# A change to a kernel

A Trainium2 kernel in raw Bass. Each change is traced through the code before it is run; then its result is given, and at the end why.

## The inputs

From the reference program:

~~~python
kernel_name = 'mk_early_fusion_d2_tok_img768_r4_841083'
~~~

The reference program's inputs, by name, type and shape:

~~~text
x: float32 [64, 3, 64, 64]
txt: float32 [64, 32, 192]
L0_tok_conv_w: float32 [192, 3, 16, 16]
L0_tok_conv_b: float32 [192]
L0_tok_pos_table: float32 [1024, 192]
L0_attn_ln1_w: float32 [192]
L0_attn_ln1_b: float32 [192]
L0_attn_ln2_w: float32 [192]
L0_attn_ln2_b: float32 [192]
L0_attn_decay: float32 [192]
L0_attn_first: float32 [192]
L0_attn_Wk_a: float32 [192, 192]
L0_attn_Wv_a: float32 [192, 192]
L0_attn_Wr_a: float32 [192, 192]
L0_attn_Wo_a: float32 [192, 192]
L0_attn_Wk_f: float32 [768, 192]
L0_attn_Wv_f: float32 [192, 768]
L0_attn_Wr_f: float32 [192, 192]
L0_ffn_w_fc: float32 [768, 192]
L0_ffn_b_fc: float32 [768]
L0_ffn_w_proj: float32 [192, 768]
L0_ffn_b_proj: float32 [192]
L0_ffn_alpha_e: float32 [3]
L0_ffn_alpha_r: float32 [3]
L1_attn_w_in: float32 [576, 192]
L1_attn_w_out: float32 [192, 192]
L1_ffn_router_w: float32 [8, 192]
L1_ffn_w1: float32 [8, 512, 192]
L1_ffn_w2: float32 [8, 192, 512]
~~~

## The kernel

This version passes the check below. Parts that the changes do not touch are left out, as marked.

~~~python
from contextlib import ExitStack
import numpy as np
import concourse.bass as bass
from concourse import mybir
F32 = mybir.dt.float32
BF16 = mybir.dt.bfloat16
U32 = mybir.dt.uint32
I32 = mybir.dt.int32
ALU = mybir.AluOpType
ACT = mybir.ActivationFunctionType
AX = mybir.AxisListType
RMAX = bass.bass_isa.ReduceOp.max
# ... lines 13 to 21 left out
HID = 768
HCH = HID // P
# ... lines 24 to 91 left out
        PS = ctx.enter_context(nc.psum_tensor("PS", [P, 8, 512], F32))
# ... lines 93 to 135 left out
def mix_and_expand(nc, straight, passed, a, sem, sb_, PS, H, ident, identb, ones, neghalf, win, wmax, SC, LAST, LA, Q, K, V,
                   XT, MX, wf):
    scope = ExitStack()
    with scope:
# ... lines 140 to 159 left out
        wvf = sb("wvf", [P, HCH, C])
# ... lines 161 to 163 left out
        w1 = sb("w1", [P, HCH, C])
        alpha = sb("alpha", [P, 2, 3])
        aij = sb("aij", [P, 3, 3])
        hmask = sb("hmask", [P, HCH, 9])
        gc = sb("gc", [P, 3, HCH])
        gp_ = sb("gp_", [P, HCH, 9])
        cut = sb("cut", [P, 1])
        bfc = sb("bfc", [P, HCH])
# ... lines 172 to 194 left out
        kf = sb("kf", [P, HCH, GT])
        gl = sb("gl", [P, HCH, GT])
# ... lines 197 to 237 left out
        s = {n: sem("p1_" + n) for n in (
# ... lines 239 to 242 left out
            "relu", "gatemm", "gate", "down", "ff", "h1", "x2b", "upf", "gelu", "downf", "h2", "w0_ready", "w1_ready", "wmaxes",
# ... lines 244 to 257 left out
        with nc.Block() as block:
# ... lines 259 to 370 left out
                    if i == EARLY:
                        last_inverses(1, slice(0, 3 * EARLY))
                inverse(FFN, "var3", "rstd3", END)
                last_inverses(2, three(EARLY))
                last_inverses(3, three(END))
            @block.tensor
            def _(pe):
                def turn(src, dst, turned):
                    for c in range(2):
                        for j in range(3):
                            mm = pe.transpose(dst[0:HC, c, j * P:(j + 1) * P], src[:, j, c * HC:(c + 1) * HC],
                                              ident[:, :])
                    mm.then_inc(s[turned], 1)
                def embed(g):
                    pe.wait_ge(s["second" if g == 1 else "first"], 16 if g <= 1 else g * 16)
                    for k in range(KC):
                        mm = pe.matmul(embedding(g), patch(g)[:, k, :], cw[:, k, :],
                                       start=k == 0, stop=k == KC - 1, skip_group_check=True)
                    mm.then_inc(s["embedded"], 1)
                def part(w, ps):
                    r = rows(ps)
                    for c in range(2):
                        pe.matmul(r[:, 0:GB, 0:T], wkvr[:, c, w, 0:P], hT[:, c, :], start=c == 0, stop=c == 1)
                    for half in range(2):
                        tok = slice(half * GT // 2, (half + 1) * GT // 2)
                        for c in range(2):
                            mm = pe.matmul(r[64 * half:64 * half + 64, GB:ROWS, 0:T], wkvr[:, c, w, P:C],
                                           hT[:, c, tok], start=c == 0, stop=c == 1)
                    mm.then_inc(s["kvr"], 1)
                def first_turn(g):
                    pe.wait_ge(s["norm1"], g * 3 + 3)
                    if 0 <= g - 2:
                        pe.wait_ge(s["relu0"], (g - 2) * HCH + 2)
                    turn(hn, first_slot(g), "turned1")
                def keys_values_receptance(g):
                    pe.wait_ge(s["hT"], g * 4 + 4)
                    if g >= 2:
                        pe.wait_ge(s["relu0"], (g - 1) * HCH)
                    part(0, slot(K_SLOT))
                    if g >= 2:
                        pe.wait_ge(s["gate"], g - 1)
                    part(1, slot(V_SLOT))
                    part(2, slot(R_SLOT))
                def attention(g):
                    pe.wait_ge(s["y"], g * 2 + 2)
                    if g == 0:
                        pe.wait_ge(s["mix_w"], 64)
                    for j, (Y, r0, nr) in enumerate(((YP, 0, 8), (YX, 0, 4), (YX, 4, 4))):
                        Y = Y[:, :, :]
                        up = Y[:, r0:r0 + nr, :].rearrange("p r t -> p (r t)")
                        low = Y[:, GB:ROWS, :].rearrange("p r t -> p (r t)")
                        o = slot(ATTN)[:, j // 2, (j % 2) * 256:(j % 2) * 256 + C]
                        pe.matmul(o, up, wo[:, 0, :], start=True, stop=False,
                                  skip_group_check=True)
                        if j == 0:
                            for q in (0, 64):
                                mm = pe.matmul(o[q:q + 64, :], low[q:q + 64, :], wo[q:q + 64, 1, :],
                                               start=False, stop=True, skip_group_check=True)
                        else:
                            q = 64 * (j - 1)
                            mm = pe.matmul(o, low[q:q + 64, :], wo[q:q + 64, 1, :],
                                           start=False, stop=True, skip_group_check=True)
                    mm.then_inc(s["attn"], 1)
                def ffn_turn(g):
                    pe.wait_ge(s["norm3"], g * 3 + 3)
                    turn(hx, slot(ffn_slot(g)), "turned3")
                def ffn_up(g):
                    pe.wait_ge(s["xf"], g * 2 + 2)
                    if g == 0:
                        pe.wait_ge(s["w0_ready"], 3)
                    if g < EARLY:
                        pe.wait_ge(s["r_in"], g + 3)
                        pe.wait_ge(s["v_in"], (g + 3) * 2)
                    elif g == EARLY:
                        pe.wait_ge(s["gate"], NG)
                    for m in range(HCH):
                        if g == EARLY and m == 4:
                            pe.wait_ge(s["h1"], NG)
                        for c in range(2):
                            mm = pe.matmul(slot(opened(g)[m // 2])[:, m % 2, 0:GT], w0[:, c, m * P:(m + 1) * P],
# ... lines 451 to 466 stand in the diff
                    turn(hx, slot(MIX_TURN), "turned2")
                def mix_up(g):
                    pe.wait_ge(s["hT2"], g * 2 + 2)
                    if g == 0:
                        pe.wait_ge(s["r_in"], 2)
                    if g == END:
                        pe.wait_ge(s["qk_in"], 4)
                    for m in range(HCH):
                        if g == END and m == 2:
                            pe.wait_ge(s["xf"], EARLY * 2 + 2)
                        for c in range(2):
                            mm = pe.matmul(slot(UP[m // 2])[:, m % 2, 0:GT], wkf[:, c, m * P:(m + 1) * P],
                                           hT2[:, c, :], start=c == 0, stop=c == 1)
                        mm.then_inc(s["up"], 1)
                    if g == 0:
                        pe.wait_ge(s["v_in"], 4)
                        pe.wait_ge(s["late"], 16 * NL)
                    elif g == END:
                        pe.wait_ge(s["v4_in"], 1)
                    else:
                        pe.wait_ge(s["h2"], g)
                    for j in range(3):
                        for c in range(2):
                            mm = pe.matmul(slot(GATE)[:, j // 2, (j % 2) * 256:(j % 2) * 256 + C],
# ... lines 491 to 502 stand in the diff
                    if g == 0:
                        pe.wait_ge(s["relu0"], EARLY * HCH + HCH)
                    elif g == 1:
                        pe.wait_ge(s["gelu"], END * HCH + 4)
                    else:
                        pe.wait_ge(s["xg"], g * 4)
                    for c in range(2):
                        for j in range(3):
                            mm = pe.transpose(slot(last_slot(g))[0:HC, c, j * P:(j + 1) * P],
                                              hg[:, g % 2, j, c * HC:(c + 1) * HC], ident[:, :])
                    mm.then_inc(s["turned4"], 1)
                def queries_keys(g, k):
                    pe.wait_ge(s["xg"], g * 4 + 4)
                    if g == 0 and k == 0:
                        pe.wait_ge(s["h1"], END)
                    if g >= 2:
                        pe.wait_ge(s["qk_in"], g * 4 - 2 + 2 * k)
                    for h in range(2):
                        m = 2 * k + h
                        for c in range(2):
                            mm = pe.matmul(slot(QK_SLOTS[k])[0:HC, h, 0:GT], win[:, c, m * HC:(m + 1) * HC],
                                           XT[:, c, g * GT:(g + 1) * GT],
                                           start=c == 0, stop=c == 1)
                        mm.then_inc(s["qk"], 1)
                def last_values(g):
                    if g == 0:
                        pe.wait_ge(s["gate"], END)
                    elif g == 1:
                        pe.wait_ge(s["h2"], NG)
                    else:
                        pe.wait_ge(s["v4_in"], g)
                    for q in range(4):
                        for c in range(2):
                            mm = pe.matmul(slot(V4_SLOT)[0:HC, q // 2, (q % 2) * 256:(q % 2) * 256 + C],
                                           XT[:, c, g * GT + 2 * q * T:g * GT + 2 * (q + 1) * T],
                                           win[:, c, 2 * C:3 * C], start=c == 0, stop=c == 1)
                    mm.then_inc(s["v4"], 1)
                pe.wait_ge(s["conv_w"], 16)
                embed(0)
                embed(1)
                pe.wait_ge(s["consts"], 12)
                first_turn(0)
                pe.wait_ge(s["kvr_w"], 32)
                for i in range(-1, END):
                    keys_values_receptance(i + 1)
                    if 0 <= i and i + 2 < NG:
                        pe.wait_ge(s["k_in"], (i + 2) * 2)
                        embed(i + 2)
                    if 1 <= i:
                        ffn_turn(i - 1)
                    if 0 <= i:
                        if i + 2 == NG:
                            pe.wait_ge(s["k_in"], NG * 2)
                        attention(i)
                    if 1 <= i:
                        ffn_up(i - 1)
                    if 0 <= i:
                        mix_turn(i)
                    if 1 <= i:
                        ffn_down(i - 1)
                    if 0 <= i:
                        mix_up(i)
                    if i + 2 < NG:
                        first_turn(i + 2)
                    if 0 <= i:
                        mix_down(i)
                attention(END)
                last_turn(0)
                queries_keys(0, 0)
                queries_keys(0, 1)
                mix_turn(END)
                last_values(0)
                pe.wait_ge(s["qk_in"], 2)
                ffn_turn(EARLY)
                mix_up(END)
                mix_down(END)
                ffn_up(EARLY)
                ffn_turn(END)
                ffn_down(EARLY)
                ffn_up(END)
# ... lines 583 to 591 left out
            def _(act):
# ... lines 593 to 656 left out
                def gelus(g):
                    for m in range(HCH):
                        act.wait_ge(s["upf"], g * HCH + m + 1)
                        act.activation(gl[:, m, :], slot(opened(g)[m // 2])[:, m % 2, 0:GT], ACT.Gelu_apprx_tanh,
                                       bias=bfc[:, m:m + 1]).then_inc(s["gelu"], 1)
                def relu_squared(g):
                    for m in range(HCH):
                        act.wait_ge(s["up"], g * HCH + m + 1)
                        act.activation(kf[:, m, :], slot(UP[m // 2])[:, m % 2, 0:GT], ACT.Relu
                                       ).then_inc(s["relu0"], 1)
                        act.wait_ge(s["relu0"], g * HCH + m + 1)
                        act.activation(kf[:, m, :], kf[:, m, :], ACT.Square).then_inc(s["relu"], 1)
# ... lines 669 to 744 left out
            def _(v):
# ... lines 746 to 888 left out
                def choice_factors():
# ... lines 890 to 898 left out
                    one(v.tensor_tensor(gp_[:, :, :], hmask[:, :, :],
                                        bcast(aij[:, :, :].rearrange("p i j -> p (i j)"), HCH, 1), ALU.mult))
# ... lines 901 to 909 left out
                def choice_weights_in():
# ... lines 911 to 914 left out
                    for i, (e0, e1) in enumerate(((0, 96), (96, 144), (144, 192))):
                        for m in range(HCH):
# ... lines 917 to 1015 left out
def attend(nc, straight, early, a, sem, sb_, PS, SC, ident, identb, ones, Q, K, V, XT, MX, LA, wf, wout, Qi, KMX, CX):
    scope = ExitStack()
    with scope:
# ... lines 1019 to 1053 left out
        with nc.Block() as block:
# ... lines 1055 to 1072 left out
            def _(pe):
                def scores(turn):
# ... lines 1075 to 1083 left out
                    for slot in range(2):
                        for e in range(2):
                            b = 4 * n + 2 * slot + e
                            tok = slice(b * T, b * T + T)
                            for c in range(2):
                                for j in range(3):
                                    r = slice(32 * j, 32 * j + 32)
                                    col = slot * 4 * T + c * 2 * T
                                    mm = pe.matmul(PS[64 * e:64 * e + T, 3 * (n % 2) + j, col:col + 2 * T].rearrange(
                                        "p (o t) -> p o t", o=2), Qi[r, c, tok], KM[r, :, c, tok],
                                        start=True, stop=True, skip_group_check=True)
                    mm.then_inc(s["scores"], 1)
                def move(r):
# ... lines 1097 to 1100 left out
                    for e in range(2):
                        for o in range(2):
# ... lines 1103 to 1105 left out
                            mm = pe.matmul(dst, perm[:, e, o, :], src, start=True, stop=True, skip_group_check=True)
# ... lines 1107 to 1122 left out
                def products(n):
# ... lines 1124 to 1126 left out
                    for slot in range(2):
                        pe.wait_ge(s["at"], 2 * n + slot + 1)
                        for e in range(2):
                            b = 4 * n + 2 * slot + e
                            for c in range(2):
                                for j in range(3):
                                    k = 2 * j + c
                                    mm = pe.matmul(PS[32 * j:32 * j + 32, 4 + 2 * (g % 2) + c, b % GB * T:b % GB * T + T],
                                                   Vbd[:, b, 32 * (3 * c + j):32 * (3 * c + j) + 32],
                                                   AT[:, 2 * (n % 2) + slot, k * PP + 64 * e:k * PP + 64 * e + T],
                                                   start=True, stop=True, skip_group_check=True)
# ... lines 1138 to 1517 left out
def route(nc, straight, passed, a, sem, sb_, PS, H, ident, neghalf, W1, W2, PR, ONE, imp, blocks, X_rows):
    scope = ExitStack()
    with scope:
# ... lines 1521 to 1562 left out
        with nc.Block() as block:
# ... lines 1564 to 1599 left out
            def _(pe):
# ... lines 1601 to 1609 left out
                def logits(g):
                    pe.wait_ge(s["xs"], g * 2 + 2)
                    for j in range(3):
                        for c in range(2):
                            t = g * 3 + j
                            mm = pe.matmul(PS[:, 4 + t // HALF, t * NE:(t + 1) * NE], xs[:, g % 2, c, j * P:(j + 1) * P],
                                           rw[:, c, :], start=c == 0, stop=c == 1, skip_group_check=True)
# ... lines 1617 to 1802 left out
def experts(nc, straight, passed, sem, sb_, PS, ident, W1, W2, PR, ONE, imp, GK, blocks, X_rows, Y_rows, H, out):
    scope = ExitStack()
    with scope:
# ... lines 1806 to 1829 left out
        with nc.Block() as block:
# ... lines 1831 to 1863 left out
            def _(pe):
# ... lines 1865 to 1869 left out
                def up(b, par):
# ... lines 1871 to 1876 left out
                    for m in range(2):
                        for half in range(2):
                            k = 2 * half + m
                            pe.matmul(out(k), Wb[:, par, k * P:(k + 1) * P], xT[:, par, 1 - half, :],
                                      start=True, stop=False, skip_group_check=True)
                        for half in range(2):
                            r = slice(64 * half, 64 * half + 64)
                            mm = pe.matmul(out(2 * half + m), Wb[r, par, ID + m * P:ID + (m + 1) * P],
                                           xT[r, par, half, :], start=False, stop=True, skip_group_check=True)
# ... lines 1886 to 1972 left out
def _layouts(np_, i):
# ... lines 1974 to 1988 left out
    t["Wv_f"] = i["L0_attn_Wv_f"].T.reshape(HCH, P, C).transpose(1, 0, 2)
    t["w_fc"] = fold(i["L0_ffn_w_fc"])
    t["w_proj"] = i["L0_ffn_w_proj"].T.reshape(HCH, P, C).transpose(1, 0, 2)
# ... lines 1992 to 1996 left out
    t["b_fc"] = i["L0_ffn_b_fc"].reshape(HCH, P).T
    t["b_proj"] = i["L0_ffn_b_proj"].reshape(1, C)
    widths = np_.array([r * e for e in EMBEDS for r in RATIOS])
    t["hmask"] = (np_.arange(HID).reshape(HCH, P).T[:, :, None] < widths).astype(np_.float32)
# ... lines 2001 to 2031 left out
~~~

## The check

Each version is built for the chip and then run in the instruction-level simulator with its race detector on. The run must end, and the outputs must be finite and agree with the reference within bounds. A version can fail by a data race, a semaphore race, a deadlock, NaN or inf, wrong values, a read of memory that it has not written, or a refusal by the build. The simulator fills memory that was never written with NaN and refuses most reads of bytes that still belong to an earlier tile.

## Change 1, to the kernel above

~~~diff
--- before.py
+++ after.py
@@ -451,16 +451,16 @@
                                            xf[:, c, :], start=c == 0, stop=c == 1)
                         mm.then_inc(s["upf"], 1)
                 def ffn_down(g):
-                    pe.wait_ge(s["gelu"], g * HCH + HCH)
                     if g == 0:
                         pe.wait_ge(s["w1_ready"], 3 * HCH)
                     if g == END:
                         pe.wait_ge(s["h2"], END)
-                    for j in range(3):
-                        for m in range(HCH):
+                    for m in range(HCH):
+                        pe.wait_ge(s["gelu"], g * HCH + m + 1)
+                        for j in range(3):
                             mm = pe.matmul(slot(CLOSE)[:, j // 2, (j % 2) * 256:(j % 2) * 256 + C],
                                            gl[:, m, j * P:(j + 1) * P], w1[:, m, :],
-                                           start=m == 0, stop=m == HCH - 1)
+                                           start=m == 0 and j != 1, stop=m == HCH - 1, skip_group_check=True)
                     mm.then_inc(s["downf"], 1)
                 def mix_turn(g):
                     pe.wait_ge(s["norm2"], g * 3 + 3)
@@ -491,12 +491,12 @@
                                            hT2[:, c, j * P:(j + 1) * P], wrf[:, c, :], start=c == 0, stop=c == 1)
                     mm.then_inc(s["gatemm"], 1)
                 def mix_down(g):
-                    pe.wait_ge(s["relu"], g * HCH + HCH)
-                    for j in range(3):
-                        for m in range(HCH):
+                    for m in range(HCH):
+                        pe.wait_ge(s["relu"], g * HCH + m + 1)
+                        for j in range(3):
                             mm = pe.matmul(slot(DOWN)[:, j // 2, (j % 2) * 256:(j % 2) * 256 + C],
                                            kf[:, m, j * P:(j + 1) * P], wvf[:, m, :],
-                                           start=m == 0, stop=m == HCH - 1)
+                                           start=m == 0 and j != 1, stop=m == HCH - 1, skip_group_check=True)
                     mm.then_inc(s["down"], 1)
                 def last_turn(g):
                     pe.wait_ge(s["norm4"], g * 3 + 3)
~~~

### Trace

1. Diff order.
   - `ffn_down`: the single wait `gelu >= g*HCH+HCH` goes. In its place is `gelu >= g*HCH+m+1` inside the m loop.
   - `ffn_down` loops: m becomes the outer loop and j the inner. Output is `slot(CLOSE)`, operands are `gl` and `w1`.
   - `ffn_down` flags: `start` becomes `m == 0 and j != 1`, and `skip_group_check=True` is added.
   - `mix_down`: the same three edits with `relu`, `kf`, `wvf` and `slot(DOWN)`.

2. Accumulation flags. HID = 768 and P = 128, so HCH = 6. The output index is `[:, j // 2, (j % 2) * 256 : ... + C]`: j=0 is in the first bank from column 0, j=1 in the first bank from column 256, j=2 in the second bank from column 0. Does interleaving three open groups lose a partial sum? At m=0, j=0 starts and clears the whole first bank's written bits on all four quadrants (128 output partitions). j=1 has no start, finds its bits clear and overwrites. j=2 starts alone in the other bank. At m=1..5 every group adds, and no later start clears anything. The Trainium skill's PSUM page gives exactly this idiom: `first_mm` only on the first matmul in the bank and quadrants, with disjoint columns for the groups. With C at most 256 the columns are disjoint, so the flags give correct sums.

3. Semaphore counts. `gelus` adds 1 to `gelu` per m after writing `gl[:, m, :]`. PE reads `gl[:, m]` after `g*6+m+1`: for g=0 that is 1, 4 at m=3, 6 at m=5. `relu_squared` adds 1 to `relu` after the Square of `kf[:, m]`, and PE waits for the same numbers. Each printed increment comes from the one ACT queue in order. SBUF operands are therefore ready, values are met once each, and no cycle is formed by weaker waits. `w1_ready` and `h2` at END still precede every matmul.

4. What else did the removed full wait order? It also put every ACT read of the up-projection PSUM before the down matmuls. Is `slot(DOWN)` or `slot(CLOSE)` one of the slots ACT reads? The slot constants are left out, so they have to come from printed waits.

5. Slot count. PS is `[P, 8, 512]` F32, eight 2 KiB banks. A slot is indexed by `m % 2`, so it has two banks, giving four slots. `mix_up` writes m=0..5 into `UP[m // 2]` with no relu wait between, so UP must be three different slots. It then writes `slot(GATE)`, again with no relu wait, so GATE is the fourth. UP and GATE together fill PSUM, and DOWN must therefore equal GATE or a member of UP.

6. DOWN against GATE. `mix_up(0)` waits `v_in >= 4` just before writing GATE, and `keys_values_receptance` waits `gate >= g-1` just before `part(1, slot(V_SLOT))`; this points to V_SLOT being GATE. If DOWN were also there, V would overwrite the down result of the preceding `mix_down`, and a wait on its consumer (`h1`) would be needed; none stands there. In `ffn_up(EARLY)` the `gate >= NG` wait comes first and `h1 >= NG` only at m=4, so these guard different slots. DOWN is then one of the UP slots.

7. Which one? `first_turn(i+2)` waits `relu0 >= i*6+2`, the two reads of `UP[0]`, and runs before `mix_down(i)`; its transposes wait there to be copied into hT, with no hT wait before `mix_down`. So DOWN is not that slot, which leaves `UP[1]` (m=2,3) or `UP[2]` (m=4,5). Either choice suffices below.

8. First trip, i=0, g=0. PE order is `mix_up(0)`, `first_turn(2)` if NG allows, `mix_down(0)`. The first turn has waited for `relu0 >= 2` at most. At m=0 `mix_down` waits `relu >= 1`: ACT has done Relu and Square of m=0. PE then issues j=0,1,2 into both banks of DOWN. ACT still has to execute `act.activation(kf[:, m, :], slot(UP[m // 2])[:, m % 2, 0:GT], ACT.Relu)` for m=2..5, including both m values held in DOWN. Nothing printed places those reads before the PE writes. The old wait `relu >= 6` did so, and it has gone. The two engines meet on the same bank and quadrants, and the up data is overwritten before use. The same page lists such a meeting as a PSUM collision.

9. Does a later wait rescue it? Waiting for `relu >= 2..6` at m=1..5 comes after the first write, so no. A middle trip g repeats the numbers offset by g*6. At END, `mix_up(END)` directly precedes `mix_down(END)`, with no relu wait in between.

10. `ffn_down`. `mix_up(g)` waits `h2 >= g` before GATE alone, so CLOSE is the GATE slot, which is V_SLOT. `ffn_up` for g < EARLY waits `r_in` and `v_in` for the slots it opens, so V_SLOT is among `opened(g)`. Whichever index it has, that slot holds two m values, and `gelu >= g*6+1` leaves at least one of them unread when m=0 starts writing. The same unordered pair arises here, later in time.

11. Weighing. Flags, counts and SBUF reads close. The certain fault is PE writing DOWN at m=0 while ACT's Relu reads of m=2..5 in the same slot are unordered, met first in `mix_down(0)`, with `ffn_down` next. Wrong values would follow from the overwritten activations, but the race detector sees the unordered access first. The slot numbers are inferred rather than printed, which leaves a small doubt. The forecast is a data race.

Verdict before the run: it fails with a data race (chance of passing: 5 in 100).

### Result

The version failed with a data race.

~~~text
PsumBankConflict: PSUM bank conflict (core 0): PE WRITE(PS) and the earlier Activation READ(PS) both use PSUM bank 6, partitions 0-31, and nothing orders them: the earlier instruction is Activation instruction #48 and engine PE is only synchronized with Activation instructions through #46.
Prior Instruction I-1731 : ACT Activation wait:S[p1_up]>=3 out=[dt.float32@kf_set+768:[[2304, 128], [1, 384]]] in=[dt.float32@PS_set+3072:[[4096, 128], [1, 384]], 0, 1, 0] func=ActivationFunctionType.Relu  update:S[p1_relu0]++1
Current Instruction I-408 :  PE Matmult wait:S[p1_relu]>=1 out=[dt.float32@PS_set+3072:[[4096, 128], [1, 192]]] in=[dt.float32@wvf_set:[[1152, 128], [1, 192]], dt.float32@kf_set:[[2304, 128], [1, 128]]] start_tensor_calc=True stop_tensor_calc=False tile_size=(128, 128) tile_position=(0, 0) 
~~~

## Trying a fix

Step 8 found this fault. The message's `relu>=1` matmul writes bank 6 at `PS` offset 3072; ACT's `kf` offset 768 marks m=2, so `DOWN` is `UP[1]`. The repair needs `relu0` through m=3, plus a guard for step 10's likely `CLOSE` overlap.

~~~diff
--- before.py
+++ after.py
@@ -456,4 +456,6 @@
                     if g == END:
                         pe.wait_ge(s["h2"], END)
+                    else:
+                        pe.wait_ge(s["gelu"], g * HCH + HCH)
                     for m in range(HCH):
                         pe.wait_ge(s["gelu"], g * HCH + m + 1)
@@ -492,4 +494,5 @@
                     mm.then_inc(s["gatemm"], 1)
                 def mix_down(g):
+                    pe.wait_ge(s["relu0"], g * HCH + 4)
                     for m in range(HCH):
                         pe.wait_ge(s["relu"], g * HCH + m + 1)
~~~

Four Relu reads empty both banks of `UP[1]` before the first down write, while the loops and flags stay changed. Before END, `ffn_down` waits for all six Gelu reads, because the index of `CLOSE` in `opened(g)` is not printed. At END no such wait is added: `ffn_up(END)` runs before the `h2 >= END` wait, so its slots likely exclude `CLOSE`. That inference is the main risk. The awaited increments need no later PE work, so no deadlock is expected. Chance of passing: 88 in 100.

The patched version passed the check.

The run confirms that ordering `DOWN` after `relu0` of m=3 closes the reported conflict; the patched version was not run on a chip. `mix_down` is cured and keeps part of its overlap: its first matmul no longer starts after the first chunk alone, but after the Relu of m=3. In `ffn_down` the full `gelu` wait before END orders more than the fault is shown to need and gives up the early start there. That hunk, and its absence at END, rest on left-out slot numbers, and no run tested the hunk alone.

## Why change 1 failed

The deciding rule, from the Trainium skill's PSUM page and from the check, is that two engines need ordering per bank and quadrant, whatever the state of the SBUF operands. Before the change, the full `relu` and `gelu` waits put ACT's reads of the up results ahead of every down matmul.

A chip would be harmed: up data can be overwritten before it is read, and simultaneous access raises `PSUM_COLLISION`.

The trace in hindsight. Step 8 decided it, and its finding holds.

Step 11 is false in "Relu reads of m=2..5 in the same slot": a slot holds two m values, and `DOWN` holds only m=2 and m=3.

Steps 5 to 7 inferred slots whose constants are left out; the message settles `UP[1]` over `UP[2]`. Step 10's place for `CLOSE` within `opened(g)` stays inferred, and no run reported a fault there. The patched version waits for the whole group before END, which covers any index. At END it keeps `gelu >= g*HCH+m+1` and passes, which fits a `CLOSE` outside the slots opened there.

To carry over. When one full wait is split into per-chunk waits so that matmuls start earlier, check whether their PSUM output reuses banks of inputs that another engine still reads; the first matmul into such a bank must be ordered after the last of those reads of it, as well as after its operand chunk is ready.
